# A change to a kernel

A Trainium2 kernel in Tile for eight cores. Each change is traced through the code before it is run; then its result is given, and at the end why.

## The inputs

From the reference program:

~~~python
kernel_name = 'mk_prb_d1_jaxref_r4_e6328b'
~~~

The reference program's inputs, by name, type and shape, before any split over the cores:

~~~text
L0_attn_x: bfloat16 [2, 2048, 256]
L0_attn_W_in: bfloat16 [256, 1024]
L0_attn_conv_w: bfloat16 [4, 1, 512]
L0_attn_conv_b: bfloat16 [512]
L0_attn_W_x: bfloat16 [512, 96]
L0_attn_W_dt: bfloat16 [64, 512]
L0_attn_b_dt: bfloat16 [512]
L0_attn_A_log: bfloat16 [512, 16]
L0_attn_D: bfloat16 [512]
L0_attn_W_out: bfloat16 [512, 256]
L0_ffn_gate_w: bfloat16 [15, 256]
L0_ffn_fc1_w: bfloat16 [15, 512, 256]
L0_ffn_fc1_b: bfloat16 [15, 512]
L0_ffn_geglu_mult: bfloat16 [15, 256]
L0_ffn_fc2_w: bfloat16 [15, 256, 256]
L0_ffn_fc2_b: bfloat16 [15, 256]
L0_ffn_s_fc1_w: bfloat16 [1024, 256]
L0_ffn_s_fc1_b: bfloat16 [1024]
L0_ffn_s_geglu_mult: bfloat16 [512]
L0_ffn_s_fc2_w: bfloat16 [256, 512]
L0_ffn_s_fc2_b: bfloat16 [256]
~~~

## The kernel

This version passes the check below. Lines that stand in the diff are not repeated here, as marked.

~~~python
from contextlib import ExitStack
import numpy as np
import concourse.bass as bass
from concourse import mybir
BF = mybir.dt.bfloat16
F32 = mybir.dt.float32
ACT = mybir.ActivationFunctionType
ALU = mybir.AluOpType
ENG = mybir.EngineType
GROUPS = [list(range(8))]
ALL8 = ("core_a", "core_b", "hbm")
E = 15
NS = 16
def input_shard_spec():
    return {
        "L0_attn_A_log": (("core_b", "hbm"), None),
        "L0_ffn_fc1_w": (None, ("core_b", "hbm"), None),
        "L0_ffn_fc2_w": (None, ("core_b", "hbm"), None),
        "L0_ffn_s_fc1_w": (ALL8, None),
        "L0_ffn_s_fc2_w": (ALL8, None),
    }
def kernel(tc, ins, outs):
    nc = tc.nc
    with ExitStack() as ctx:
        ctx.enter_context(tc.manual_schedule(engines={ENG.PE, ENG.Activation, ENG.DVE, ENG.Pool, ENG.SP}))
        body(tc, nc, ins, outs, ctx)
def body(tc, nc, ins, outs, ctx):
    x = ins["L0_attn_x"]
    out = outs[0]
    const = ctx.enter_context(tc.sbuf_pool(name="const", bufs=1))
    dram = ctx.enter_context(tc.tile_pool(name="dram", bufs=1, space=bass.MemoryType.DRAM))
    accp = ctx.enter_context(tc.psum_pool(name="accp", bufs=1))
    psp = ctx.enter_context(tc.psum_pool(name="psp", bufs=4))
    yps = ctx.enter_context(tc.psum_pool(name="yps", bufs=2))
    ffp = ctx.enter_context(tc.sbuf_pool(name="ffp", bufs=3))
    cbp = ctx.enter_context(tc.sbuf_pool(name="cbp", bufs=4))
    fctx = ExitStack()
# ... lines 38 to 50 stand in the diff
    nc.gpsimd.affine_select(out=ident[:], in_=ident[:], compare_op=ALU.not_equal, fill=1.0,
                            base=0, pattern=[[-1, 128]], channel_multiplier=1)
    v1 = front.tile([56, 128], BF, name="v1")
    nc.gpsimd.dma_start(out=v1[0:16, :], in_=ins["L0_attn_conv_w"].rearrange("k o (m p) -> (k o m) p", p=128))
    nc.gpsimd.dma_start(out=v1[16:20, :], in_=ins["L0_attn_conv_b"].rearrange("(m p) -> m p", p=128))
    pid = nc.partition_id()
    q = pid % 4
    b = pid // 4
    xt = const.tile([128, 4, 256], BF, name="xt")
    xv = x.rearrange("b (c q p) d -> q b c p d", c=4, q=4)
    nc.sync.dma_start(out=xt[:], in_=xv[bass.ds(q, 1), bass.ds(b, 1)].rearrange("q b c p d -> p (q b c) d"))
    xh = front.tile([12, 256], BF, name="xh")
    xrows = x.rearrange("b t d -> (b t) d")
    r0 = b * 2048 + q * 128
    for c in range(4):
        rr = bass.ds((r0 + 4093) % 4096, 3) if c == 0 else bass.ds(r0 + (c * 512 - 3), 3)
        (nc.scalar if c < 2 else nc.gpsimd).dma_start(out=xh[3 * c:3 * c + 3, :], in_=xrows[rr, :])
    tab = np.ones((8, 12, 1), np.float32)
    tab[0, 0:3] = 0.0
    tab[4, 0:3] = 0.0
    masks = nc.inline_tensor(tab, name="halo_masks")
    hm = front.tile([12, 1], F32, name="hm")
    nc.scalar.dma_start(out=hm[:], in_=masks[bass.ds(pid, 1)].rearrange("a p o -> (a p) o"))
    nc.gpsimd.dma_start(out=v1[40:56, :], in_=ins["L0_ffn_geglu_mult"][bass.ds(b * 7, 8)].rearrange("e (m p) -> (e m) p", p=128))
    nc.gpsimd.dma_start(out=v1[20:24, :], in_=ins["L0_attn_b_dt"].rearrange("(m p) -> m p", p=128))
    nc.gpsimd.dma_start(out=v1[24:28, :], in_=ins["L0_attn_D"].rearrange("(m p) -> m p", p=128))
    nc.gpsimd.dma_start(out=v1[28:36, :], in_=ins["L0_ffn_s_fc1_b"].rearrange("(m p) -> m p", p=128))
    nc.gpsimd.dma_start(out=v1[36:40, :], in_=ins["L0_ffn_s_geglu_mult"].rearrange("(m p) -> m p", p=128))
    fc1r = front.tile([128, 8, 256], BF, name="fc1r")
    fc2r = front.tile([128, 4, 256], BF, name="fc2r")
    f1 = ins["L0_ffn_fc1_w"]
    f2 = ins["L0_ffn_fc2_w"]
    def load_half(hf):
# ... lines 84 to 195 stand in the diff
            for k in range(2):
                nc.tensor.matmul(pi[:], win[:, k, m * 128:(m + 1) * 128], xnT[:, k, 2 * hh:2 * hh + 2, :],
                                 start=(k == 0), stop=(k == 1))
            if hh == 0:
# ... lines 200 to 219 stand in the diff
    se = front.tile([128, 4], F32, name="se")
# ... lines 221 to 315 stand in the diff
        def load(self):
            if self.e is not None:
                self.cb = cbp.tile([128, 512], BF, name="cb")
                nc.sync.dma_start(out=self.cb[:], in_=cbd[self.e:self.e + 1, :].to_broadcast([128, 512]))
        def fc1(self):
            self.gl = ffp.tile([128, 2, 512], BF, name="gl")
            self.xh = ffp.tile([128, 2, 512], BF, name="fxh")
            for part, dst, func in ((2, self.gl, ACT.Gelu), (0, self.xh, ACT.Identity)):
                for j in range(2):
                    p = ps([128, 4, 128], F32, "pf")
                    for k in range(2):
                        nc.tensor.matmul(p[:], self.lw1(part + j, k), xnT[:, k, :, 3:131], start=(k == 0), stop=(k == 1))
                    nc.scalar.activation(out=dst[:, j, :], in_=p[:].rearrange("p c t -> p (c t)"), func=func, bias=self.bias(part + j))
        def mul(self):
            nc.vector.tensor_tensor(out=self.gl[:], in0=self.gl[:], in1=self.xh[:], op=ALU.mult)
        def weigh(self):
            if self.e is not None:
                nc.gpsimd.tensor_tensor(out=self.gl[:], in0=self.gl[:], in1=self.cb[:].unsqueeze(1).to_broadcast([128, 2, 512]), op=ALU.mult)
        def fc2(self):
            nr = 8 if self.e is None else 4
            for c in range(4):
                for j in range(2):
                    nc.tensor.matmul(acc[:, c, :].rearrange("p (r d) -> p r d", r=nr), self.gl[:, j, c * 128:(c + 1) * 128],
# ... lines 339 to 367 stand in the diff
    S = 16
    bcs = {}
    dls = {}
    das = {}
    hs = {}
    pys = {}
    def load_bc(s):
        c, g = s // 4, s % 4
        bb = bcp.tile([128, 4, 512], BF, name="bb")
        cm = bcp.tile([128, 4, 512], BF, name="cm")
        for t, o in ((bb, 0), (cm, 16)):
            nc.sync.dma_start(out=t[:].rearrange("p n (r i) -> p n r i", r=4),
                              in_=bcd[o + 4 * g:o + 4 * g + 4, c, bass.ds(b4, 4), :].unsqueeze(0).to_broadcast([128, 4, 4, 128]))
        bcs[s] = (bb, cm)
# ... lines 382 to 390 stand in the diff
        da = dap.tile([128, 4, 512], F32, name="da")
        for i in range(4):
# ... lines 393 to 421 stand in the diff
        ys = dlp.tile([128, 2, 4, 128], BF, name="ys")
        pv = pys[c][:].rearrange("p (r i) -> p r i", r=4)
        nc.scalar.copy(out=ys[:, 0], in_=pv)
        if c == 3:
# ... lines 426 to 480 stand in the diff
~~~

## The check

Each version is built for the chip and then run in the instruction-level simulator with its race detector on. The run must end, and the outputs must be finite and agree with the reference within bounds. A version can fail by a data race, a semaphore race, a deadlock, NaN or inf, wrong values, a read of memory that it has not written, or a refusal by the build. The simulator fills memory that was never written with NaN and refuses most reads of bytes that still belong to an earlier tile. Tile gives a tile its slot at its first write; tiles of one tag take their slots in the order in which the code first writes them, while other ready work may be reordered; a deadlock over slots is found when the kernel is built.

## Change 1, to the kernel above

~~~diff
--- before.py
+++ after.py
@@ -38,13 +38,15 @@
     front = fctx.enter_context(tc.sbuf_pool(name="front", bufs=1))
     def ps(shape, dt, name):
         return psp.tile(shape, dt, name=name, tag="ps")
-    win = front.tile([128, 2, 1024], BF, name="win")
+    def ps2(shape, dt, name):
+        return yps.tile(shape, dt, name=name, tag="py")
+    win = front.tile([128, 2, 512], BF, name="win")
+    win2 = const.tile([128, 2, 512], BF, name="win2")
     s1r = front.tile([128, 256], BF, name="s1r")
     s2r = front.tile([32, 512], BF, name="s2r")
     gw = front.tile([15, 256], BF, name="gw")
     wx = front.tile([128, 4, 96], BF, name="wx")
     nc.sync.dma_start(out=s1r[:], in_=ins["L0_ffn_s_fc1_w"][:, :])
-    nc.sync.dma_start(out=s2r[:], in_=ins["L0_ffn_s_fc2_w"][:, :])
     nc.scalar.dma_start(out=gw[:], in_=ins["L0_ffn_gate_w"][:, :])
     ident = const.tile([128, 128], BF, name="ident")
     nc.gpsimd.memset(ident[:], 0.0)
@@ -84,112 +86,104 @@
         nc.sync.dma_start(out=fc1r[:, 4 * hf:4 * hf + 4, :], in_=f1[bass.ds(b * 7 + 4 * hf, 4)].rearrange("e r d -> r e d"))
         nc.sync.dma_start(out=fc2r[:, 2 * hf:2 * hf + 2, :],
                           in_=f2[bass.ds(b * 7 + 4 * hf, 4)].rearrange("e d f -> (e d) f").rearrange("(i p) f -> p i f", p=128))
+    winv = ins["L0_attn_W_in"].rearrange("(k p) n -> p k n", p=128)
+    nc.sync.dma_start(out=win[:], in_=winv[:, :, 0:512])
+    nc.sync.dma_start(out=s2r[:], in_=ins["L0_ffn_s_fc2_w"][:, :])
     load_half(0)
-    nc.sync.dma_start(out=win[:], in_=ins["L0_attn_W_in"].rearrange("(k p) n -> p k n", p=128))
     nc.sync.dma_start(out=wx[:], in_=ins["L0_attn_W_x"].rearrange("(m p) n -> p m n", p=128))
     wdt = front.tile([64, 512], BF, name="wdt")
     nc.sync.dma_start(out=wdt[:], in_=ins["L0_attn_W_dt"][:, :])
+    alog = front.tile([128, NS], BF, name="alog")
+    nc.sync.dma_start(out=alog[:], in_=ins["L0_attn_A_log"][:, :])
     v2 = front.tile([60, 128], BF, name="v2")
     nc.sync.dma_start(out=v2[:], in_=ins["L0_ffn_fc1_b"].rearrange("e (m p) -> (e m) p", p=128))
-    alog = front.tile([128, NS], BF, name="alog")
-    nc.sync.dma_start(out=alog[:], in_=ins["L0_attn_A_log"][:, :])
     wout = const.tile([128, 4, 256], BF, name="wout")
     nc.sync.dma_start(out=wout[:], in_=ins["L0_attn_W_out"].rearrange("(m p) n -> p m n", p=128))
     load_half(1)
+    nc.sync.dma_start(out=win2[:], in_=winv[:, :, 512:1024])
     b2 = front.tile([16, 256], BF, name="b2")
     nc.sync.dma_start(out=b2[0:15, :], in_=ins["L0_ffn_fc2_b"][:, :])
     nc.sync.dma_start(out=b2[15:16, :], in_=ins["L0_ffn_s_fc2_b"].rearrange("(o n) -> o n", o=1))
     st = front.tile([128, 5, 6], F32, name="st")
     mv = front.tile([128, 5, 2], F32, name="mv")
-    rstd = front.tile([128, 5], F32, name="rstd")
+    rstd = front.tile([128, 4], F32, name="rstd")
+    rsth = front.tile([12, 1], F32, name="rsth")
     xn = front.tile([128, 4, 256], BF, name="xn")
     xnh = front.tile([12, 256], BF, name="xnh")
     comb = front.tile([128, 4, 16], BF, name="comb")
-    nc.vector.memset(rstd[:], 1.0)
     nc.vector.memset(comb[:, :, 15:16], 1.0)
     for c in range(4):
         nc.vector.bn_stats(out=st[:, c, :], in_=xt[:, c, :])
     for c in range(4):
         nc.vector.bn_aggr(out=mv[:, c, :], in_=st[:, c, :])
+    nc.vector.tensor_scalar(out=rstd[:], in0=mv[:, 0:4, 1], scalar1=1e-5, scalar2=None, op0=ALU.add)
+    nc.scalar.activation(out=rstd[:], in_=rstd[:], func=ACT.Sqrt)
     nc.vector.bn_stats(out=st[0:12, 4, :], in_=xh[:])
-    nc.vector.bn_aggr(out=mv[0:12, 4, :], in_=st[0:12, 4, :])
-    nc.vector.tensor_scalar(out=rstd[:, 0:4], in0=mv[:, 0:4, 1], scalar1=1e-5, scalar2=None, op0=ALU.add)
-    nc.vector.tensor_scalar(out=rstd[0:12, 4:5], in0=mv[0:12, 4, 1:2], scalar1=1e-5, scalar2=None, op0=ALU.add)
-    nc.scalar.activation(out=rstd[:], in_=rstd[:], func=ACT.Sqrt)
     nc.vector.reciprocal(out=rstd[:], in_=rstd[:])
     for c in range(4):
         nc.vector.tensor_scalar(out=xn[:, c, :], in0=xt[:, c, :], scalar1=mv[:, c, 0:1], scalar2=rstd[:, c:c + 1],
                                 op0=ALU.subtract, op1=ALU.mult)
-    nc.vector.tensor_tensor(out=rstd[0:12, 4:5], in0=rstd[0:12, 4:5], in1=hm[:], op=ALU.mult)
-    nc.vector.tensor_scalar(out=xnh[:], in0=xh[:], scalar1=mv[0:12, 4, 0:1], scalar2=rstd[0:12, 4:5],
+        if c == 0:
+            nc.vector.bn_aggr(out=mv[0:12, 4, :], in_=st[0:12, 4, :])
+        elif c == 1:
+            nc.vector.tensor_scalar(out=rsth[:], in0=mv[0:12, 4, 1:2], scalar1=1e-5, scalar2=None, op0=ALU.add)
+            nc.scalar.activation(out=rsth[:], in_=rsth[:], func=ACT.Sqrt)
+    nc.vector.reciprocal(out=rsth[:], in_=rsth[:])
+    nc.vector.tensor_tensor(out=rsth[:], in0=rsth[:], in1=hm[:], op=ALU.mult)
+    nc.vector.tensor_scalar(out=xnh[:], in0=xh[:], scalar1=mv[0:12, 4, 0:1], scalar2=rsth[:],
                             op0=ALU.subtract, op1=ALU.mult)
-    wa = front.tile([128, 1920], BF, name="wa")
-    wb = front.tile([128, 1536], BF, name="wb")
-    wag = const.tile([128, 8, 1920], BF, name="wag")
-    wbg = const.tile([128, 8, 1536], BF, name="wbg")
+    stage = [const.tile([128, 1152 if i == 0 else 768], BF, name="stage%d" % i) for i in range(4)]
+    wag = [const.tile([128, 8, 1152 if i == 0 else 768], BF, name="wag%d" % i) for i in range(4)]
     vt = const.tile([128, 56], F32, name="vt")
     mult = vt[:, 40:56].rearrange("p (e k) -> p k e", k=2)
-    ps1 = ps([128, 2, 128], BF, "ps1")
+    pss = ps([128, 384], BF, "pss")
     for k in range(2):
-        nc.tensor.transpose(ps1[:, k, :], s1r[:, k * 128:(k + 1) * 128], ident[:])
-    ps2 = ps([128, 4, 32], BF, "ps2")
-    for k in range(4):
-        nc.tensor.transpose(ps2[:, k, :], s2r[:, k * 128:(k + 1) * 128], ident[0:32, 0:32])
-    nc.scalar.copy(out=wa[:, 0:256], in_=ps1[:].rearrange("p k f -> p (k f)"))
-    def half_weights(hf, wt, off, dve):
-        p1 = ps([128, 2, 4, 128], BF, "p1")
+        nc.tensor.transpose(pss[:, k * 128:(k + 1) * 128], s1r[:, k * 128:(k + 1) * 128], ident[:])
+    pg = ps2([128, 2, 16], BF, "pg")
+    for k in range(2):
+        nc.tensor.transpose(pg[:, k, 0:15], gw[:, k * 128:(k + 1) * 128], ident[0:15, 0:15])
+    gT = front.tile([128, 2, 15], BF, name="gT")
+    nc.scalar.copy(out=gT[:], in_=pg[:, :, 0:15])
+    def piece_transposes(i):
+        pp = ps([128, 768], BF, "pp")
         for k in range(2):
-            for i in range(4):
-                nc.tensor.transpose(p1[:, k, i, :], fc1r[:, hf * 4 + i, k * 128:(k + 1) * 128], ident[:])
-        nc.scalar.copy(out=wt[:, off:off + 1024].rearrange("p (k e f) -> p k e f", k=2, e=4), in_=p1[:])
-        p2 = ps([128, 2, 4, 64], BF, "p2")
+            for e in range(2):
+                o = (k * 2 + e) * 128
+                nc.tensor.transpose(pp[:, o:o + 128], fc1r[:, 2 * i + e, k * 128:(k + 1) * 128], ident[:])
         for k in range(2):
-            for i in range(2):
-                nc.tensor.transpose(p2[:, k, 2 * i:2 * i + 2, :].rearrange("p e f -> p (e f)"),
-                                    fc2r[:, hf * 2 + i, k * 128:(k + 1) * 128], ident[:])
-        def finish():
-            nc.vector.tensor_tensor(out=wt[:, off + 1024:off + 1536].rearrange("p (k e f) -> p k e f", k=2, e=4),
-                                    in0=p2[:], in1=mult[:, :, hf * 4:hf * 4 + 4].unsqueeze(3).to_broadcast([128, 2, 4, 64]),
-                                    op=ALU.mult)
-        return finish
-    fin_a = half_weights(0, wa, 384, True)
-    pv1 = yps.tile([128, 56], BF, name="pv1", tag="py")
-    nc.tensor.transpose(pv1[:], v1[:], ident[0:56, 0:56])
+            nc.tensor.transpose(pp[:, 512 + k * 128:640 + k * 128], fc2r[:, i, k * 128:(k + 1) * 128], ident[:])
+        return pp
+    def piece_store(i, pp):
+        off = 384 if i == 0 else 0
+        nc.scalar.copy(out=stage[i][:, off:off + 512], in_=pp[:, 0:512])
+        nc.vector.tensor_tensor(out=stage[i][:, off + 512:off + 768].rearrange("p (k e f) -> p k e f", k=2, e=2),
+                                in0=pp[:, 512:768].rearrange("p (k e f) -> p k e f", k=2, e=2),
+                                in1=mult[:, :, 2 * i:2 * i + 2].unsqueeze(3).to_broadcast([128, 2, 2, 64]), op=ALU.mult)
     xnT = const.tile([128, 2, 4, 131], BF, name="xnT")
     pt = ps([128, 2, 4, 128], BF, "pt")
-    for k in range(2):
-        for c in range(4):
+    for c in range(4):
+        for k in range(2):
             nc.tensor.transpose(pt[:, k, c, :], xn[:, c, k * 128:(k + 1) * 128], ident[:])
-    ph = yps.tile([128, 2, 4, 3], BF, name="ph", tag="py")
+    ph = ps2([128, 2, 4, 3], BF, "ph")
     for k in range(2):
         nc.tensor.transpose(ph[:, k, :, :].rearrange("p c t -> p (c t)"), xnh[:, k * 128:(k + 1) * 128], ident[0:12, 0:12])
+    pv1 = ps2([128, 56], BF, "pv1")
+    nc.tensor.transpose(pv1[:], v1[:], ident[0:56, 0:56])
     nc.scalar.copy(out=xnT[:, 1, :, 3:131], in_=pt[:, 1])
     nc.vector.tensor_copy(out=xnT[:, 0, :, 3:131], in_=pt[:, 0])
     nc.vector.tensor_copy(out=xnT[:, :, :, 0:3], in_=ph[:])
     nc.vector.tensor_copy(out=vt[:], in_=pv1[:])
-    nc.vector.tensor_tensor(out=wa[:, 256:384].rearrange("p (k f) -> p k f", k=4), in0=ps2[:],
-                            in1=vt[:, 36:40].unsqueeze(2).to_broadcast([128, 4, 32]), op=ALU.mult)
-    fin_a()
-    with tc.collective(replica_groups=GROUPS, shared_outs=[wag[:]], sems=1) as cc:
-        inc = cc.remote_dma_broadcast_einops(wag[:], wa[:], remote_sem=cc.sems[0], repeat="R p f -> S p R f")
-        cc.wait_inc(cc.sems[0], inc, acquire=[wag[:]])
-    def wslot(e):
-        hf, i = (0, e) if e < 8 else (1, e - 7)
-        return (wag, 384, hf, i) if i < 4 else (wbg, 0, hf, i - 4)
-    def w1(e, mm, k):
-        t, off, hf, i = wslot(e)
-        o = off + (k * 4 + i) * 128
-        return t[:, hf * 4 + mm, o:o + 128]
-    def w2(e, k):
-        t, off, hf, i = wslot(e)
-        o = off + 1024 + (k * 4 + i) * 64
-        return t[:, hf * 4:hf * 4 + 4, o:o + 64]
     diag = front.tile([128, 16, 128], BF, name="diag")
     xs = front.tile([128, 4, 4, 131], BF, name="xs")
-    u = front.tile([128, 4, 512], BF, name="u")
-    us = front.tile([128, 4, 512], BF, name="us")
+    u = const.tile([128, 4, 512], BF, name="u")
     sres = const.tile([128, 4, 512], BF, name="sres")
     ex = front.tile([128, 4, 2, 4, 2, 128], BF, name="ex")
+    for m in range(4):
+        for k in range(4):
+            i = k * 4 + m
+            (nc.vector if m == 0 else nc.gpsimd).tensor_scalar(out=diag[:, i, :], in0=ident[:], scalar1=vt[:, i:i + 1],
+                                                              scalar2=None, op0=ALU.mult)
+    plg = ps2([128, 4, 16], F32, "plg")
     for m in range(4):
         for hh in range(2):
             pi = ps([128, 2, 131], F32, "pi")
@@ -200,20 +194,41 @@
                 nc.scalar.copy(out=xs[:, m, 0:2, :], in_=pi[:])
             else:
                 nc.vector.tensor_copy(out=xs[:, m, 2:4, :], in_=pi[:])
-        for k in range(4):
-            i = k * 4 + m
-            nc.vector.tensor_scalar(out=diag[:, i, :], in0=ident[:], scalar1=vt[:, i:i + 1], scalar2=None, op0=ALU.mult)
-    pg = yps.tile([128, 2, 16], BF, name="pg", tag="py")
-    for k in range(2):
-        nc.tensor.transpose(pg[:, k, 0:15], gw[:, k * 128:(k + 1) * 128], ident[0:15, 0:15])
-    gT = front.tile([128, 2, 15], BF, name="gT")
-    nc.vector.tensor_copy(out=gT[:], in_=pg[:, :, 0:15])
-    plg = yps.tile([128, 4, 16], F32, name="plg", tag="py")
+        if m == 0:
+            for k in range(4):
+                nc.tensor.transpose(pss[:, 256 + k * 32:288 + k * 32], s2r[:, k * 128:(k + 1) * 128], ident[0:32, 0:32])
+            nc.scalar.copy(out=stage[0][:, 0:256], in_=pss[:, 0:256])
+            nc.vector.tensor_tensor(out=stage[0][:, 256:384].rearrange("p (k f) -> p k f", k=4),
+                                    in0=pss[:, 256:384].rearrange("p (k f) -> p k f", k=4),
+                                    in1=vt[:, 36:40].unsqueeze(2).to_broadcast([128, 4, 32]), op=ALU.mult)
+    pp0 = piece_transposes(0)
+    piece_store(0, pp0)
     for c in range(4):
         for k in range(2):
             nc.tensor.matmul(plg[:, c, 0:15], xnT[:, k, c, 3:131], gT[:, k, :], start=(k == 0), stop=(k == 1))
+    cc0 = tc.collective(replica_groups=GROUPS, shared_outs=[wag[0][:]], sems=1)
+    with cc0 as cc:
+        inc = cc.remote_dma_broadcast_einops(wag[0][:], stage[0][:], remote_sem=cc.sems[0], repeat="R p f -> S p R f")
+        cc.wait_inc(cc.sems[0], inc, acquire=[wag[0][:]])
+    bcd = dram.tile([32, 4, 8, 128], BF, name="bcd")
+    cbd = dram.tile([16, 512], BF, name="cbd")
+    ogd = dram.tile([8, 128, 3, 256], BF, name="ogd")
+    rx1 = dram.tile([128, 3, 8, 2, 128], BF, name="rx1")
+    yrd = [dram.tile([128, 8, 128], BF, name="yrd%d" % c) for c in range(3)]
+    rx0 = const.tile([128, 8, 2, 128], BF, name="rx0")
+    yr3 = const.tile([128, 8, 128], BF, name="yr3")
+    og = const.tile([128, 8, 256], BF, name="og")
+    cc = ctx.enter_context(tc.collective(
+        replica_groups=GROUPS, sems=12,
+        shared_outs=[bcd[:], rx0[:], rx1[:], ogd[:], og[:], yr3[:]] + [t[:] for t in wag[1:]] + [t[:] for t in yrd]))
+    sem_ids = iter(range(12))
+    def send(dst, src, **pattern):
+        sem = cc.sems[next(sem_ids)]
+        inc = cc.remote_dma_broadcast_einops(dst, src, remote_sem=sem, **pattern)
+        cc.wait_inc(sem, inc, acquire=[dst])
+    def send_weights(i):
+        send(wag[i][:], stage[i][:], repeat="R p f -> S p R f")
     lg = front.tile([128, 4, 15], F32, name="lg")
-    nc.vector.tensor_copy(out=lg[:], in_=plg[:, :, 0:15])
     t8 = front.tile([128, 4, 8], F32, name="t8")
     nm = front.tile([128, 4], F32, name="nm")
     el = front.tile([128, 4, 15], F32, name="el")
@@ -221,95 +236,80 @@
     den = front.tile([128, 4], F32, name="den")
     combf = front.tile([128, 4, 15], F32, name="combf")
     negA = const.tile([128, NS], F32, name="negA")
-    for c in range(4):
-        nc.vector.max(out=t8[:, c, :], in_=lg[:, c, :])
-    nc.vector.tensor_scalar(out=nm[:], in0=t8[:, :, 0], scalar1=-1.0, scalar2=None, op0=ALU.mult)
-    for c in range(4):
-        nc.scalar.activation(out=el[:, c, :], in_=lg[:, c, :], func=ACT.Exp, bias=nm[:, c:c + 1], accum_out=se[:, c:c + 1])
-    nc.scalar.activation(out=negA[:], in_=alog[:], func=ACT.Exp)
+    px = ps2([96, 512], F32, "px")
     for m in range(4):
         pc = ps([128, 4, 128], F32, "pc")
         for k in range(4):
             nc.tensor.matmul(pc[:], diag[:, k * 4 + m, :], xs[:, m, :, k:k + 128], start=(k == 0), stop=(k == 3))
         nc.scalar.activation(out=u[:, m, :], in_=pc[:].rearrange("p c t -> p (c t)"), func=ACT.Silu, bias=vt[:, 16 + m:17 + m])
+        if m >= 2:
+            nc.tensor.matmul(px[:], wx[:, m - 2, :], u[:, m - 2, :], start=(m == 2), stop=False)
+    for m in range(2, 4):
+        nc.tensor.matmul(px[:], wx[:, m, :], u[:, m, :], start=False, stop=(m == 3))
+    nc.vector.tensor_copy(out=lg[:], in_=plg[:, :, 0:15])
+    for c in range(4):
+        nc.vector.max(out=t8[:, c, :], in_=lg[:, c, :])
+    nc.vector.tensor_scalar(out=nm[:], in0=t8[:, :, 0], scalar1=-1.0, scalar2=None, op0=ALU.mult)
+    xdbl = front.tile([96, 512], BF, name="xdbl")
+    nc.vector.tensor_copy(out=xdbl[0:64], in_=px[0:64])
+    nc.vector.tensor_copy(out=xdbl[64:96], in_=px[64:96])
+    send(bcd[:], xdbl[64:96, :].rearrange("n (c i) -> n c i", c=4), repeat="R n c i -> S n c R i")
+    pds = []
+    for m in range(4):
+        pd = ps([128, 512], F32, "pd")
+        nc.tensor.matmul(pd[:], wdt[:, m * 128:(m + 1) * 128], xdbl[0:64, :], start=True, stop=True)
+        pds.append(pd)
+    for lo, hi in ((0, 1), (1, 4)):
+        for m in range(4):
+            nc.scalar.activation(out=ex[:, lo:hi, 0, m, 0, :], in_=pds[m][:, lo * 128:hi * 128].rearrange("p (c i) -> p c i", i=128),
+                                 func=ACT.Softplus, bias=vt[:, 20 + m:21 + m])
+    uv = u[:].rearrange("p m (c i) -> p c m i", c=4)
+    for c in range(4):
+        nc.vector.tensor_tensor(out=ex[:, c, 0, :, 1, :], in0=ex[:, c, 0, :, 0, :], in1=uv[:, c], op=ALU.mult)
+        nc.vector.tensor_copy(out=ex[:, c, 1], in_=ex[:, c, 0])
+    send(rx0[:], ex[:, 0].rearrange("p b m a i -> p (b m) a i"), rearrange="R p S a i -> S p R a i")
+    for c in range(4):
+        nc.scalar.activation(out=el[:, c, :], in_=lg[:, c, :], func=ACT.Exp, bias=nm[:, c:c + 1], accum_out=se[:, c:c + 1])
+    nc.scalar.activation(out=negA[:], in_=alog[:], func=ACT.Exp)
+    nc.vector.tensor_scalar(out=negA[:], in0=negA[:], scalar1=-1.0, scalar2=None, op0=ALU.mult)
     for c in range(4):
         nc.vector.scalar_tensor_tensor(out=combf[:, c, :], in0=lg[:, c, :], scalar=t8[:, c, 2:3], in1=el[:, c, :],
                                        op0=ALU.is_ge, op1=ALU.mult, accum_out=den[:, c:c + 1])
     nc.vector.scalar_tensor_tensor(out=den[:], in0=se[:], scalar=1e-20, in1=den[:], op0=ALU.mult, op1=ALU.add)
     nc.vector.reciprocal(out=den[:], in_=den[:])
     nc.vector.tensor_tensor(out=comb[:, :, 0:15], in0=combf[:], in1=den[:].unsqueeze(2).to_broadcast([128, 4, 15]), op=ALU.mult)
-    nc.vector.tensor_scalar(out=negA[:], in0=negA[:], scalar1=-1.0, scalar2=None, op0=ALU.mult)
-    px = yps.tile([96, 512], F32, name="px", tag="py")
-    res_ps = []
-    for m in range(4):
-        if m == 2:
-            for mm in range(2):
-                pr = ps([128, 4, 128], F32, "pr")
-                for k in range(2):
-                    nc.tensor.matmul(pr[:], win[:, k, 512 + mm * 128:512 + (mm + 1) * 128], xnT[:, k, :, 3:131],
-                                     start=(k == 0), stop=(k == 1))
-                res_ps.append(pr)
-        nc.tensor.matmul(px[:], wx[:, m, :], u[:, m, :], start=(m == 0), stop=(m == 3))
-    xdbl = front.tile([96, 512], BF, name="xdbl")
-    nc.vector.tensor_copy(out=xdbl[0:64], in_=px[0:64])
-    nc.vector.tensor_copy(out=xdbl[64:96], in_=px[64:96])
-    for mm in range(2):
-        nc.scalar.activation(out=sres[:, mm, :], in_=res_ps[mm][:].rearrange("p c t -> p (c t)"), func=ACT.Silu)
-    for mm in range(2, 4):
-        pr = ps([128, 4, 128], F32, "pr")
-        for k in range(2):
-            nc.tensor.matmul(pr[:], win[:, k, 512 + mm * 128:512 + (mm + 1) * 128], xnT[:, k, :, 3:131],
-                             start=(k == 0), stop=(k == 1))
-        nc.scalar.activation(out=sres[:, mm, :], in_=pr[:].rearrange("p c t -> p (c t)"), func=ACT.Silu)
-    bcd = dram.tile([32, 4, 8, 128], BF, name="bcd")
-    cbd = dram.tile([16, 512], BF, name="cbd")
-    ogd = dram.tile([8, 128, 3, 256], BF, name="ogd")
-    rx0 = const.tile([128, 8, 2, 128], BF, name="rx0")
-    rx1 = const.tile([128, 3, 8, 2, 128], BF, name="rx1")
-    yr = [const.tile([128, 8, 128], BF, name="yr%d" % c) for c in range(4)]
-    og = const.tile([128, 8, 256], BF, name="og")
-    cc = ctx.enter_context(tc.collective(replica_groups=GROUPS, sems=9,
-                                         shared_outs=[bcd[:], rx0[:], rx1[:], wbg[:], ogd[:], og[:]] + [t[:] for t in yr]))
-    def send(i, dst, src, **pattern):
-        inc = cc.remote_dma_broadcast_einops(dst, src, remote_sem=cc.sems[i], **pattern)
-        cc.wait_inc(cc.sems[i], inc, acquire=[dst])
-    send(0, bcd[:], xdbl[64:96, :].rearrange("n (c i) -> n c i", c=4), repeat="R n c i -> S n c R i")
-    for m in range(4):
-        pd = ps([128, 512], F32, "pd")
-        nc.tensor.matmul(pd[:], wdt[:, m * 128:(m + 1) * 128], xdbl[0:64, :], start=True, stop=True)
-        nc.scalar.activation(out=ex[:, :, 0, m, 0, :], in_=pd[:].rearrange("p (c i) -> p c i", c=4), func=ACT.Softplus,
-                             bias=vt[:, 20 + m:21 + m])
-    uv = u[:].rearrange("p m (c i) -> p c m i", c=4)
-    nc.vector.tensor_tensor(out=ex[:, 0, 0, :, 1, :], in0=ex[:, 0, 0, :, 0, :], in1=uv[:, 0], op=ALU.mult)
-    nc.vector.tensor_copy(out=ex[:, 0, 1], in_=ex[:, 0, 0])
-    for c in range(1, 4):
-        nc.vector.tensor_tensor(out=ex[:, c, 0, :, 1, :], in0=ex[:, c, 0, :, 0, :], in1=uv[:, c], op=ALU.mult)
-        nc.vector.tensor_copy(out=ex[:, c, 1], in_=ex[:, c, 0])
-    send(1, rx0[:], ex[:, 0].rearrange("p b m a i -> p (b m) a i"), rearrange="R p S a i -> S p R a i")
-    send(2, rx1[:], ex[:, 1:4].rearrange("p c b m a i -> p c (b m) a i"), rearrange="R p c S a i -> S p c R a i")
-    pcb = yps.tile([16, 4, 128], BF, name="pcb", tag="py")
+    pcb = ps2([16, 4, 128], BF, "pcb")
     for c in range(4):
         nc.tensor.transpose(pcb[:, c, :], comb[:, c, :], ident[:])
     cbT = front.tile([16, 512], BF, name="cbT")
     nc.vector.tensor_copy(out=cbT[:], in_=pcb[:].rearrange("e c t -> e (c t)"))
-    nc.sync.dma_start(out=cbd[:], in_=cbT[:])
-    pv2 = yps.tile([128, 60], BF, name="pv2", tag="py")
+    nc.gpsimd.dma_start(out=cbd[:], in_=cbT[:])
+    acc = accp.tile([128, 4, 256], F32, name="acc")
+    for c in range(4):
+        nc.tensor.matmul(acc[:, c, :], cbT[:, c * 128:(c + 1) * 128], b2[:], start=(c % 2 == 0), stop=False, skip_group_check=True)
+    pv2 = ps2([128, 60], BF, "pv2")
     nc.tensor.transpose(pv2[:], v2[:], ident[0:60, 0:60])
     fb = const.tile([128, 60], F32, name="fb")
     nc.vector.tensor_copy(out=fb[:], in_=pv2[:])
-    fin_b = half_weights(1, wb, 0, False)
-    fin_b()
-    send(3, wbg[:], wb[:], repeat="R p f -> S p R f")
-    wod = front.tile([128, 4, 256], BF, name="wod")
+    wod = const.tile([128, 4, 256], BF, name="wod")
     for m in range(4):
-        nc.vector.tensor_scalar(out=wod[:, m, :], in0=wout[:, m, :], scalar1=vt[:, 24 + m:25 + m], scalar2=None, op0=ALU.mult)
-    nc.vector.tensor_tensor(out=us[:], in0=u[:], in1=sres[:], op=ALU.mult)
-    acc = accp.tile([128, 4, 256], F32, name="acc")
-    for c in range(4):
-        nc.tensor.matmul(acc[:, c, :], cbT[:, c * 128:(c + 1) * 128], b2[:], start=(c % 2 == 0), stop=False, skip_group_check=True)
-    for c in range(4):
-        for m in range(4):
-            nc.tensor.matmul(acc[:, c, :], us[:, m, c * 128:(c + 1) * 128], wod[:, m, :], start=False, stop=False, skip_group_check=True)
+        nc.gpsimd.tensor_scalar(out=wod[:, m, :], in0=wout[:, m, :], scalar1=vt[:, 24 + m:25 + m], scalar2=None, op0=ALU.mult)
+    pps = [piece_transposes(i) for i in range(1, 4)]
+    for i in range(1, 4):
+        piece_store(i, pps[i - 1])
+    send(rx1[:], ex[:, 1:4].rearrange("p c b m a i -> p c (b m) a i"), rearrange="R p c S a i -> S p c R a i")
+    send_weights(1)
+    def wslot(e):
+        hf, i = (0, e) if e < 8 else (1, e - 7)
+        return wag[i // 2], (384 if i < 2 else 0), hf, i % 2
+    def w1(e, mm, k):
+        t, off, hf, i = wslot(e)
+        o = off + (k * 2 + i) * 128
+        return t[:, hf * 4 + mm, o:o + 128]
+    def w2(e, k):
+        t, off, hf, i = wslot(e)
+        o = off + 512 + (k * 2 + i) * 64
+        return t[:, hf * 4:hf * 4 + 4, o:o + 64]
     class Unit:
         def __init__(self, lw1, lw2, bias, e):
             self.lw1, self.lw2, self.bias, self.e = lw1, lw2, bias, e
@@ -339,29 +339,16 @@
                                      self.lw2(j), start=False, stop=False, skip_group_check=True)
     units = []
     for s in range(2):
-        units.append(Unit(lambda mm, k, s=s: wag[:, (mm // 2) * 4 + 2 * s + mm % 2, k * 128:(k + 1) * 128],
-                          lambda k, s=s: wag[:, :, 256 + (2 * s + k) * 32:256 + (2 * s + k) * 32 + 32],
+        units.append(Unit(lambda mm, k, s=s: wag[0][:, (mm // 2) * 4 + 2 * s + mm % 2, k * 128:(k + 1) * 128],
+                          lambda k, s=s: wag[0][:, :, 256 + (2 * s + k) * 32:256 + (2 * s + k) * 32 + 32],
                           lambda mm, s=s: vt[:, 28 + (mm // 2) * 4 + 2 * s + mm % 2:29 + (mm // 2) * 4 + 2 * s + mm % 2], None))
-    for e in (0, 1, 2, 3, 7, 8, 9, 10, 4, 5, 6, 11, 12, 13, 14):
+    for e in (0, 1, 7, 8, 2, 3, 9, 10, 4, 5, 11, 12, 6, 13, 14):
         units.append(Unit(lambda mm, k, e=e: w1(e, mm, k), lambda k, e=e: w2(e, k),
                           lambda mm, e=e: fb[:, e * 4 + mm:e * 4 + mm + 1], e))
-    NPRE = 3
-    pre, units = units[:NPRE], units[NPRE:]
-    for un in pre:
-        un.load()
-    for un in units[:2]:
-        un.load()
-    for i, un in enumerate(pre):
-        un.fc1()
-        un.mul()
-        un.weigh()
-        if i:
-            pre[i - 1].fc2()
-    pre[-1].fc2()
     fctx.close()
     bcp = ctx.enter_context(tc.sbuf_pool(name="bcp", bufs=3, reuse_waits="tile"))
     scp = ctx.enter_context(tc.sbuf_pool(name="scp", bufs=4, reuse_waits="tile"))
-    dap = ctx.enter_context(tc.sbuf_pool(name="dap", bufs=3, reuse_waits="tile"))
+    dap = ctx.enter_context(tc.sbuf_pool(name="dap", bufs=4, reuse_waits="tile"))
     dlp = ctx.enter_context(tc.sbuf_pool(name="dlp", bufs=2, reuse_waits="tile"))
     hlast = const.tile([128, NS], BF, name="hlast")
     b4 = b * 4
@@ -382,9 +369,12 @@
     def pick(c):
         dl = dlp.tile([128, 512], BF, name="dl")
         du = dlp.tile([128, 512], BF, name="du")
-        r = rx0[:] if c == 0 else rx1[:, c - 1]
         for a, t in ((0, dl), (1, du)):
-            nc.vector.tensor_copy(out=t[:].rearrange("p (r i) -> p r i", r=4), in_=r[:, bass.ds(b4, 4), a, :])
+            tv = t[:].rearrange("p (r i) -> p r i", r=4)
+            if c == 0:
+                nc.vector.tensor_copy(out=tv, in_=rx0[:, bass.ds(b4, 4), a, :])
+            else:
+                nc.sync.dma_start(out=tv, in_=rx1[:, c - 1, bass.ds(b4, 4), a, :])
         dls[c] = (dl, du)
     def exps(s):
         c, g = s // 4, s % 4
@@ -393,29 +383,38 @@
             n = 4 * g + i
             nc.scalar.activation(out=da[:, i, :], in_=dls[c][0][:], func=ACT.Exp, scale=negA[:, n:n + 1])
         das[s] = da
+    def binput(s):
+        bb = bcs[s][0]
+        nc.vector.tensor_tensor(out=bb[:], in0=bb[:], in1=dls[s // 4][1][:].unsqueeze(1).to_broadcast([128, 4, 512]), op=ALU.mult)
     def scan(s):
         c, g = s // 4, s % 4
         bb = bcs[s][0]
-        nc.vector.tensor_tensor(out=bb[:], in0=bb[:], in1=dls[c][1][:].unsqueeze(1).to_broadcast([128, 4, 512]), op=ALU.mult)
         h = scp.tile([128, 4, 512], BF, name="h")
+        hs[s] = h
         for i in range(4):
             n = 4 * g + i
             nc.vector.tensor_tensor_scan(out=h[:, i, :], data0=das[s][:, i, :], data1=bb[:, i, :],
                                          initial=0.0 if c == 0 else hlast[:, n:n + 1], op0=ALU.mult, op1=ALU.add)
+            if i == 1 and s + 1 < S:
+                binput(s + 1)
+            if s == S - 1 and i == 2:
+                obs_send()
+    def hsave(s):
+        c, g = s // 4, s % 4
         if c < 3:
-            nc.vector.tensor_copy(out=hlast[:, 4 * g:4 * g + 4], in_=h[:, :, 511])
-        hs[s] = h
+            nc.vector.tensor_copy(out=hlast[:, 4 * g:4 * g + 4], in_=hs[s][:, :, 511])
     def hc(s):
         h, cm = hs[s], bcs[s][1]
         if s < S - 1:
             nc.gpsimd.tensor_tensor(out=h[:], in0=h[:], in1=cm[:], op=ALU.mult)
         else:
-            nc.gpsimd.tensor_tensor(out=h[:, 0:2], in0=h[:, 0:2], in1=cm[:, 0:2], op=ALU.mult)
-            nc.vector.tensor_tensor(out=h[:, 2:4], in0=h[:, 2:4], in1=cm[:, 2:4], op=ALU.mult)
+            for i in range(3):
+                nc.gpsimd.tensor_tensor(out=h[:, i], in0=h[:, i], in1=cm[:, i], op=ALU.mult)
+            nc.vector.tensor_tensor(out=h[:, 3], in0=h[:, 3], in1=cm[:, 3], op=ALU.mult)
     def ysum(s):
         c, g = s // 4, s % 4
         if g == 0:
-            pys[c] = yps.tile([128, 512], F32, name="py", tag="py")
+            pys[c] = ps2([128, 512], F32, "py")
         for i in range(4):
             nc.tensor.matmul(pys[c][:], ident[:], hs[s][:, i, :], start=(g == 0 and i == 0), stop=(g == 3 and i == 3))
     def yexchange(c):
@@ -426,55 +425,86 @@
             nc.vector.tensor_copy(out=ys[:, 1], in_=pv)
         else:
             nc.scalar.copy(out=ys[:, 1], in_=pv)
-        send(4 + c, yr[c][:], ys[:].rearrange("p d r i -> p (d r) i"), rearrange="R p S i -> S p R i")
+        send((yr3 if c == 3 else yrd[c])[:], ys[:].rearrange("p d r i -> p (d r) i"), rearrange="R p S i -> S p R i")
     def ygate(c):
         yg = dlp.tile([128, 4, 128], BF, name="yg")
-        nc.vector.tensor_tensor(out=yg[:], in0=yr[c][:, bass.ds(b4, 4), :], in1=sres[:, :, c * 128:(c + 1) * 128], op=ALU.mult)
+        if c == 3:
+            src = yr3[:, bass.ds(b4, 4), :]
+        else:
+            nc.sync.dma_start(out=yg[:], in_=yrd[c][:, bass.ds(b4, 4), :])
+            src = yg[:]
+        nc.vector.tensor_tensor(out=yg[:], in0=src, in1=sres[:, :, c * 128:(c + 1) * 128], op=ALU.mult)
         for m in range(4):
             nc.tensor.matmul(acc[:, c, :], yg[:, m, :], wout[:, m, :], start=False, stop=(m == 3), skip_group_check=True)
     outv = out.rearrange("b (c q p) d -> c p b q d", c=4, q=4)
+    def obs_send():
+        obs = dlp.tile([128, 3, 256], BF, name="obs")
+        nc.vector.tensor_tensor(out=obs[:], in0=acc[:, 0:3, :], in1=xt[:, 0:3, :], op=ALU.add)
+        send(ogd[:], obs[:], repeat="R p c f -> S R p c f")
+        for c in range(3):
+            for bb_ in range(2):
+                nc.sync.dma_start(out=outv[c, :, bb_], in_=ogd[4 * bb_:4 * bb_ + 4, :, c, :].rearrange("q p d -> p q d"))
+    def residual_gate():
+        for m in range(4):
+            pr = ps([128, 4, 128], F32, "pr")
+            for k in range(2):
+                nc.tensor.matmul(pr[:], win2[:, k, m * 128:(m + 1) * 128], xnT[:, k, :, 3:131], start=(k == 0), stop=(k == 1))
+            nc.scalar.activation(out=sres[:, m, :], in_=pr[:].rearrange("p c t -> p (c t)"), func=ACT.Silu)
+    def skip_path():
+        nc.vector.tensor_tensor(out=u[:], in0=u[:], in1=sres[:], op=ALU.mult)
+        for c in range(4):
+            for m in range(4):
+                nc.tensor.matmul(acc[:, c, :], u[:, m, c * 128:(c + 1) * 128], wod[:, m, :], start=False, stop=False, skip_group_check=True)
+    fc1_at = {0: [0, 1], 3: [2, 3], 4: [4, 5], 6: [6, 7], 7: [8, 9], 9: [10, 11], 10: [12, 13], 12: [14, 15], 13: [16]}
+    exp_at = {1: [2, 3, 4], 4: [5, 6, 7], 7: [8, 9, 10], 10: [11, 12, 13], 13: [14, 15]}
+    mul_at = {1: [0, 1], 4: [2, 3], 5: [4, 5], 7: [6, 7], 8: [8, 9], 10: [10, 11], 11: [12, 13], 13: [14, 15], 14: [16]}
     load_bc(0)
     load_bc(1)
     load_bc(2)
     pick(0)
-    nu = len(units)
+    binput(0)
+    exps(0)
+    exps(1)
     for s in range(S):
-        if s % 2 == 0:
-            exps(s)
-            exps(s + 1)
-        if s + 2 < nu:
-            units[s + 2].load()
+        if s == S - 1:
+            for i in mul_at.get(s - 1, ()):
+                units[i].fc2()
         scan(s)
+        hsave(s)
         hc(s)
-        if s < nu:
-            units[s].fc1()
         if s >= 1:
             ysum(s - 1)
-        if 1 <= s <= nu:
-            units[s - 1].mul()
-            units[s - 1].weigh()
-        if 2 <= s <= nu + 1:
-            units[s - 2].fc2()
+        for i in fc1_at.get(s, ()):
+            units[i].load()
+            units[i].fc1()
+        if s == 1:
+            pick(1)
+        for t in exp_at.get(s, ()):
+            exps(t)
+        if s == 2:
+            residual_gate()
+        for i in mul_at.get(s, ()):
+            units[i].mul()
+            units[i].weigh()
+        for i in mul_at.get(s - 1, ()) if s < S - 1 else ():
+            units[i].fc2()
+        if s == 5:
+            skip_path()
         if s % 4 == 0 and s:
             yexchange(s // 4 - 1)
         if s % 4 == 2 and s > 4:
             ygate(s // 4 - 1)
-        if s % 4 == 2 and s < 12:
-            pick(s // 4 + 1)
+        if s in (3, 7):
+            pick((s + 1) // 4 + 1)
+        if s in (1, 3):
+            send_weights((s + 3) // 2)
         if s + 3 < S:
             load_bc(s + 3)
     ysum(S - 1)
     yexchange(3)
-    obs = dlp.tile([128, 3, 256], BF, name="obs")
-    nc.vector.tensor_tensor(out=obs[:], in0=acc[:, 0:3, :], in1=xt[:, 0:3, :], op=ALU.add)
-    inc = cc.remote_dma_broadcast_einops(ogd[:], obs[:], remote_sem=cc.sems[8], repeat="R p c f -> S R p c f")
     ygate(3)
     ob = dlp.tile([128, 256], BF, name="ob")
     nc.vector.tensor_tensor(out=ob[:], in0=acc[:, 3, :], in1=xt[:, 3, :], op=ALU.add)
-    inc2 = cc.remote_dma_broadcast_einops(og[:], ob[:], remote_sem=cc.sems[8], repeat="R p f -> S p R f")
-    cc.wait_inc(cc.sems[8], inc + inc2, acquire=[ogd[:], og[:]])
-    for c in range(3):
-        for bb_ in range(2):
-            nc.sync.dma_start(out=outv[c, :, bb_], in_=ogd[4 * bb_:4 * bb_ + 4, :, c, :].rearrange("q p d -> p q d"))
+    send(og[:], ob[:], repeat="R p f -> S p R f")
     for bb_ in range(2):
         nc.scalar.dma_start(out=outv[3, :, bb_], in_=og[:, 4 * bb_:4 * bb_ + 4, :])
~~~

### Trace

1. The diff, in order.
 - Lines 38–50: adds `ps2` (pool `yps`, tag "py"). `win` shrinks to 512 columns, `win2` is new in `const`, and the s2r load moves.
 - Lines 84–: sync loads are reordered and `rstd` is split into `rstd`/`rsth`. `wa/wb/wag/wbg` become `stage[4]`/`wag[4]`. The transposes become pieces, the gate transposes move up, and diag moves mostly to Pool.
 - Lines 200–: pss is finished inside the `m == 0` trip. One collective carries wag[0]; a second has 12 semaphores. `rx1` and `yrd` move to DRAM.
 - Lines 221–: px is interleaved with pc, softplus comes from four held `pd`, `wod` is in `const` (as is `u`, in the hunk of lines 84–), and `wslot/w1/w2` are moved here and rewritten.
 - Lines 339–: new unit order, no pre-units, `dap` 4 bufs.
 - Lines 382–480: `pick` by DMA, `binput`, `hsave`, `obs_send`, `residual_gate`, `skip_path`, and the three tables.

2. PSUM tag "py", two slots. First writes run pg (A), ph (B), pv1 (A, after the `gT` copy), plg (B, after the copy from `ph`), px (A, after the `vt` copy), pcb (B, after the `lg` copy), pv2 (A, after `xdbl`), then py. Each release is written before the next claimant. `plg` and `px` live together in exactly two slots. This closes.

3. Tag "ps", four slots. pss, pt, pi(0,0) and pi(0,1) fill them. pss gets its last transposes and both its reads inside `if m == 0`, ahead of pi(1,0) in the code. Four `pd` fill all slots and the softplus loop reads each. Three `pp` follow, each read by `piece_store`. The largest is 2 KiB, so one bank each: 2 + 4 + 2 = 8 banks. ACT and DVE both read pss and pp. Tile serializes two engines on one bank, so no collision is left.

4. Does px accumulate correctly? At m = 2 the matmul uses `wx[:, 0, :]` with start, at m = 3 index 1, then 2 and 3, the last with stop. The interleaved pc groups are in other banks. The Trainium skill's PSUM page says a first matmul clears bits only over its own bank, so px keeps its sum. For `acc`, start on c = 0 and 2 only, with later groups unflagged, follows the same rule.

5. Piece layout. `stage[0]` holds s1 at 0:256, s2 at 256:384 and the expert pair from 384. fc1 is at `(k*2+e)*128` and fc2 at `512+k*128+e*64`. `w1` reads `off + (k*2+i)*128`, `w2` reads `off+512+(k*2+i)*64`, so they agree. Width 384+768 = 1152. Expert 7 gives hf 0, i = 7, hence wag[3]; expert 8 gives hf 1, i = 1, wag[0]; expert 14 gives i = 7, wag[3].

6. Is wag[3] there for expert 7? It is unit 4, fc1 at s = 4. `send_weights((s + 3) // 2)` sends 2 at s = 1 and 3 at s = 3, with `acquire=[dst]`, before s = 4. wag[1] is sent before the loop and first used at s = 6; wag[2] at s = 9.

7. Semaphores: bcd, rx0, rx1, wag1, wag2, wag3, four y exchanges, ogd and og are 12 sends on `sems=12`. Each takes its own through `next(sem_ids)`, so no wait is met by another send's increments.

8. Lifetime after `fctx.close()`: u, wod, win2, stage, vt, fb, xnT and negA are in `const`. `win`, `diag`, `xs` and `comb` are last used before it. `ex` and `xdbl` are read by sends issued before the close, and the pool reuse waits on their accessors.

9. Do `gl` slots suffice with ffp bufs = 3? At s = 4, units 2 and 3 are not yet through fc2 when fc1(4) and fc1(5) are issued. Unit 4 takes unit 1's slot (fc2 at s = 2). Unit 5 needs unit 2's, and fc2(2) comes at s = 5. So ACT stands at fc1(5). PE can write unit 5's four `p` tiles, because ACT already emptied unit 4's four. PE then meets ysum(4), which needs hc(4), scan(4) and exps(4); exps(4) ran at s = 1. mul(2) on DVE precedes scan(5), and weigh(2) on Pool follows hc(4). fc2(2) therefore runs without ACT and frees the slot.

10. The same at other trips. At s = 7 unit 9 waits on unit 6 (fc2 at s = 8): PE first does ysum(7), and mul(6) precedes scan(8), which is the one needing the blocked exps(8). At s = 10 unit 13 waits on unit 10, whose fc2 is at s = 11; ygate(1) lies before it on PE but needs only sync, DVE and an exchange from s = 8. At s = 6, 9 and 12 the releasing fc2 is in the same trip, behind fc1 on PE with no new `ps` tile between. No cycle closes.

11. Other rings. `da`, four slots: da4 at s = 1 follows scan(0), da7 at s = 4 follows scan(3), da10, da13 and da15 follow scans 6, 9 and 11. `dl/du`: pick(2) at s = 3 follows exps(3) and binput(3); pick(3) at s = 7 follows exps(7) and binput(7). exps(4) at s = 1 comes after `pick(1)`. `cb`, four slots: unit 6 at s = 6 follows weigh(2) at s = 4; unit 16 follows 12. `bb`: binput(s+1) runs inside scan(s), its load issued at the end of trip s−2.

12. Is `acc[:, 0:3]` final at `obs_send` in scan(15)? ygate(0), (1), (2) are at s = 6, 10, 14. Units 14 and 15 get fc2 at s = 14; unit 16 gets it at the head of s = 15, before the scan. skip_path was at s = 5, after residual_gate at s = 2. PE does not need scan(15) for any of it, and ygate(3) touches only c = 3. So it is final.

13. Space after the close, bytes: const about 91,800, ffp 12,288, cbp 4,096, bcp 24,576, scp 16,384, dap 32,768, dlp 14,336: about 196,200 against about 208 KiB. It fits.

14. Operands: the Pool `tensor_scalar` calls read ident, wout and vt, all SBUF; `gT` and `stage` are written from PSUM by ACT and DVE. `rsth` is fully written on 12 partitions before Sqrt, so the removed memset is not missed. hsave reads h before hc overwrites it, an order Tile tracks.

15. Forecast: no fault follows from the printed lines. The riskiest access is unit 5's `gl` write at s = 4, closed by `for i in mul_at.get(s - 1, ()) if s < S - 1 else ():`, whose fc2(2) on PE depends on nothing behind the waiting ACT. What risk remains is in the builder's handling of that forward slot wait.

Verdict before the run: it passes the check (chance of passing: 77 in 100).

### Result

The version passed the check.

## Why change 1 passed

A near version deadlocked:

~~~text
concourse.bass_interp.DeadlockException: Deadlock detected!
Tile pf_546 (needed by I-547, InstMatmult from kernel.py::326) is waiting for a slot of tag 'ps' of pool 'psp' (bufs=4); all of that tag's slots are held by pf_528, pf_532, pf_536, pf_540.
If the tiles on a line above must be live at the same time, raise bufs= for their tag or give some of them another tag.
Core 0, ins I-476, BassTilePoolBoundary (release boundary of pool front) from kernel.py::347 deadlocked waiting for instruction I-494, InstDMACopy from kernel.py::461 to complete in instruction I-476
[cut]
~~~

From that version to this one:

~~~diff
--- before.py
+++ after.py
@@ -284,4 +284,5 @@
     cbT = front.tile([16, 512], BF, name="cbT")
     nc.vector.tensor_copy(out=cbT[:], in_=pcb[:].rearrange("e c t -> e (c t)"))
+    nc.gpsimd.dma_start(out=cbd[:], in_=cbT[:])
     acc = accp.tile([128, 4, 256], F32, name="acc")
     for c in range(4):
@@ -459,5 +460,4 @@
     mul_at = {1: [0, 1], 4: [2, 3], 5: [4, 5], 7: [6, 7], 8: [8, 9], 10: [10, 11], 11: [12, 13], 13: [14, 15], 14: [16]}
     load_bc(0)
-    nc.sync.dma_start(out=cbd[:], in_=cbT[:])
     load_bc(1)
     load_bc(2)
@@ -467,4 +467,7 @@
     exps(1)
     for s in range(S):
+        if s == S - 1:
+            for i in mul_at.get(s - 1, ()):
+                units[i].fc2()
         scan(s)
         hsave(s)
@@ -484,5 +487,5 @@
             units[i].mul()
             units[i].weigh()
-        for i in mul_at.get(s - 1, ()):
+        for i in mul_at.get(s - 1, ()) if s < S - 1 else ():
             units[i].fc2()
         if s == 5:
~~~

The easiest place to break was the last reader of a `front` tile. `cbT` comes from `front`, and `fctx.close()` ends that pool before `bcp`, `scp`, `dap` and `dlp` open. In the passing version `nc.gpsimd.dma_start(out=cbd[:], in_=cbT[:])` stands right after `cbT` is written, well before the close. The sends of `xdbl` and `ex`, also `front` tiles, precede the close too.

The near version issued that copy on `nc.sync` after `load_bc(0)`, so after the close. Its message names the pair: I-476, the release boundary of `front`, waits for I-494, the `InstDMACopy` that reads `cbT`. The rule comes from the message: the boundary waits for readers of the pool's tiles, so a reader placed behind the close can end up behind the boundary that waits for it.

The message does not print what held I-494. Likely it queued on sync behind `load_bc(0)`, whose `bb` and `cm` need space that waits for `front`. The `ps` line is likely a consequence: ACT, held at `exps(0)` for a `da` tile, never empties the four `pf` tiles, so PE cannot get a fifth slot. `cbd` is still written before any `load()` reads it.

The diff's other lines do not bear on this message. They move unit 16's `fc2` ahead of `scan(15)`, whose `obs_send` reads `acc`. In the near version that read came first in the code, so it would have missed unit 16's part.

On a chip. No chip run of this version is shown, and a pass in the simulator leaves that open.

The trace in hindsight. No false statement that bears on the result was found. Step 8 came nearest the deciding place: it checks what is last used before `fctx.close()` and notes that the sends of `ex` and `xdbl` precede it. It does not list `cbT` or the copy into `cbd`, the reader on which the near version deadlocked, so the real risk was closed only in part. Steps 9 and 10 spent the care on the `gl` ring; recounted, their trips and releasing `fc2` calls hold. The twelve sends of step 7 and the 196,192 bytes behind step 13 also recount. The pass settles the doubt left in step 15 over the forward slot wait. No step rested on left-out lines.

To carry over. When a change closes a pool and opens others in its space, list every reader of the closed pool's tiles, DMA copies included, and check that each is issued before the close and not behind work that needs the freed space.
